# A change to a kernel

A Trainium2 kernel in raw Bass. Each change is traced through the code before it is run; then its result is given, and at the end why.

## The kernel

This version passes the check below.

~~~python
from contextlib import ExitStack
import numpy as np
import concourse.bass as bass
from concourse import mybir
F32 = mybir.dt.float32
F16 = mybir.dt.float16
I32 = mybir.dt.int32
ACT = mybir.ActivationFunctionType
ALU = mybir.AluOpType
P = 128
H_SCALE = 2.0 ** 8
W_SCALE = 2.0 ** 7
G_SCALE = H_SCALE * W_SCALE
EPS = 1e-5
WARM = 6
GATE_I, GATE_F, GATE_G, GATE_O = range(4)
BANKS = ((GATE_I, GATE_F), (GATE_G, GATE_O))
def build_program(nc, x, src, dst, rel, edge_w, wih, whh, bih, bhh, wl, bl, wr, rgcn_w, out):
    N, C = x.shape
    E = src.shape[0]
    T = E // N
    NR = rgcn_w.shape[0]
    K = N // P
    G = 4 * C
    HN = N // 2
    UN = 3
    IT = T // UN
    SLOTS = UN * K
    TILES = E // P
    ET = TILES // SLOTS
    assert C == P and T % UN == 0 and TILES % SLOTS == 0 and N == 512
    gate_table = [nc.dram_tensor(f"gate_table{l}", (N, 2 * G), F16, kind="Internal").ap() for l in range(2)]
    msg_table = nc.dram_tensor("msg_table", (N, NR * C), F32, kind="Internal").ap()
    msg_rows = msg_table.rearrange("n (r c) -> (n r) c", c=C)
    with ExitStack() as ctx:
        def sb(name, shape, dt):
            return ctx.enter_context(nc.sbuf_tensor(name, shape, dt))
        def sem(name):
            return ctx.enter_context(nc.semaphore(name))
        def pair(name):
            return [sem(f"{name}_{h}") for h in range(2)]
        gates = ctx.enter_context(nc.psum_tensor("gates", [P, 2, 2, 2 * HN], F32))
        work = ctx.enter_context(nc.psum_tensor("work", [P, 4, 512], F32))
        gate_bank = [gates[:, b // 2, b % 2, :] for b in range(4)]
        table_bank = [gate_bank, [work[:, b, :] for b in (0, 1, 3, 2)]]
        x_nodes = sb("x_nodes", [P, K, C], F32)
        wih_rows = [sb(f"wih_rows{l}", [P, 4, C], F32) for l in range(2)]
        whh_rows = [sb(f"whh_rows{l}", [P, 4, C], F32) for l in range(2)]
        lin_rows = sb("lin_rows", [P, 4, C], F32)
        bias_in = sb("bias_in", [1, 2, 2, G], F32)
        bias_sum = sb("bias_sum", [1, 2, G], F32)
        bias_hi = sb("bias_hi", [1, 2, G], F16)
        bias_lo = sb("bias_lo", [1, 2, G], F16)
        bl1_col = sb("bl1_col", [P, 1], F32)
        bl2_row = sb("bl2_row", [1, C], F32)
        rgcn_sb = sb("rgcn_sb", [P, NR, C], F32)
        src_by_node = sb("src_by_node", [P, K, T], I32)
        src_steps = sb("src_steps", [P, T, K], I32)
        src_edges = sb("src_edges", [P, TILES], I32)
        dst_edges = sb("dst_edges", [P, TILES], I32)
        rel_edges = sb("rel_edges", [P, TILES], I32)
        norm_edges = sb("norm_edges", [P, TILES], F32)
        dst_f = sb("dst_f", [P, TILES], F32)
        msg_index = sb("msg_index", [P, TILES], I32)
        index_now = sb("index_now", [P, SLOTS], I32)
        ident = sb("ident", [P, P], F32)
        ident_scaled = sb("ident_scaled", [P, P], F16)
        ones_row = sb("ones_row", [1, P], F32)
        ones16 = sb("ones16", [1, P], F16)
        zeros16 = sb("zeros16", [P, 512], F16)
        node_iota_i = sb("node_iota_i", [P, N], I32)
        node_iota = sb("node_iota", [P, N], F16)
        xT = sb("xT", [P, N], F32)
        wihT = [sb(f"wihT{l}", [P, G], F32) for l in range(2)]
        whh_hi = [sb(f"whh_hi{l}", [P, G], F16) for l in range(2)]
        whh_lo = [sb(f"whh_lo{l}", [P, G], F16) for l in range(2)]
        linT = sb("linT", [P, 4, C], F32)
        table_sb = sb("table_sb", [P, K, 2, G], F16)
        rows = sb("rows", [P, SLOTS, 2, G], F16)
        act_g = sb("act_g", [P, 2, HN], F32)
        act_if = sb("act_if", [P, 2, 2 * HN], F32)
        act_o = sb("act_o", [P, 2, HN], F32)
        tanh_c = sb("tanh_c", [P, 2, HN], F32)
        prod_ig = sb("prod_ig", [P, 2, HN], F32)
        prod_fc = sb("prod_fc", [P, 2, HN], F32)
        cell = sb("cell", [P, 2, HN], F32)
        h_full = sb("h_full", [P, 2, HN], F32)
        h_hi = sb("h_hi", [P, 2, HN], F16)
        h_lo = sb("h_lo", [P, 2, HN], F16)
        h1T = sb("h1T", [P, N], F32)
        y = sb("y", [P, K, C], F32)
        stats = sb("stats", [P, K, 6], F32)
        mean_var = sb("mean_var", [P, K, 2], F32)
        var_eps = sb("var_eps", [P, K], F32)
        std = sb("std", [P, K], F32)
        rstd = sb("rstd", [P, K], F32)
        x2 = sb("x2", [P, K, C], F32)
        x2T = sb("x2T", [P, N], F32)
        table2_sb = sb("table2_sb", [P, K, NR * C], F32)
        edge_rows = sb("edge_rows", [P, SLOTS, C], F32)
        msg_hi = sb("msg_hi", [P, SLOTS, C], F16)
        msg_lo = sb("msg_lo", [P, SLOTS, C], F16)
        dst_onehot = sb("dst_onehot", [P, SLOTS, N], F16)
        aggT = sb("aggT", [P, N], F32)
        result = sb("result", [P, K, C], F32)
        x_loaded = sem("x_loaded")
        wih_loaded = [sem(f"wih_loaded{l}") for l in range(2)]
        whh_loaded = [sem(f"whh_loaded{l}") for l in range(2)]
        bias_loaded = [sem(f"bias_loaded{l}") for l in range(2)]
        src_loaded = sem("src_loaded")
        lin_loaded = sem("lin_loaded")
        bl_loaded = sem("bl_loaded")
        rgcn_loaded = sem("rgcn_loaded")
        edges_loaded = sem("edges_loaded")
        ident_ready = sem("ident_ready")
        ident16_ready = sem("ident16_ready")
        iota_ready = sem("iota_ready")
        index_ready = sem("index_ready")
        edge_ready = sem("edge_ready")
        bias_ready = sem("bias_ready")
        turned = sem("turned")
        turned_act = sem("turned_act")
        turned_dve = sem("turned_dve")
        whh_ready = sem("whh_ready")
        lin_ready = sem("lin_ready")
        warm_ready = sem("warm_ready")
        projected = sem("projected")
        table_hi = sem("table_hi")
        table_lo = sem("table_lo")
        table_stored = sem("table_stored")
        rows_in = [sem(f"rows_in{s}") for s in range(SLOTS)]
        rows_free = pair("rows_free")
        index_staged = sem("index_staged")
        held = sem("held")
        gates0 = pair("gates0")
        gates1 = pair("gates1")
        if_ready = pair("if_ready")
        g_ready = pair("g_ready")
        o_ready = pair("o_ready")
        ig_ready = pair("ig_ready")
        fc_ready = pair("fc_ready")
        c_ready = pair("c_ready")
        tanh_ready = pair("tanh_ready")
        h_hi_ready = pair("h_hi_ready")
        h_full_ready = pair("h_full_ready")
        h_lo_ready = pair("h_lo_ready")
        sage_done = sem("sage_done")
        h1T_ready = sem("h1T_ready")
        ln = sem("ln")
        ln_std = sem("ln_std")
        x2_ready = sem("x2_ready")
        x2_turned = sem("x2_turned")
        x2T_ready = sem("x2T_ready")
        msg_projected = sem("msg_projected")
        msg_taken = sem("msg_taken")
        msg_stored = sem("msg_stored")
        msg_free = sem("msg_free")
        msg_hi_ready = sem("msg_hi_ready")
        msg_lo_ready = sem("msg_lo_ready")
        onehot_ready = sem("onehot_ready")
        agg_done = sem("agg_done")
        aggT_ready = sem("aggT_ready")
        agg_turned = sem("agg_turned")
        result_ready = sem("result_ready")
        result_stored = sem("result_stored")
        block = ctx.enter_context(nc.Block())
        @block.sync
        def _(sp):
            sp.dma_start(x_nodes[:, :, :], x.rearrange("(k p) c -> p k c", p=P)).then_inc(x_loaded, 16)
            sp.dma_start(bias_in[:, 0, 0, :], bih[0].rearrange("(a g) -> a g", a=1)).then_inc(bias_loaded[0], 16)
            sp.dma_start(whh_rows[0][:, :, :], whh[0].rearrange("(g p) c -> p g c", p=P)).then_inc(whh_loaded[0], 16)
            sp.dma_start(src_by_node[:, :, :], src.rearrange("(k p t) -> p k t", p=P, k=K)).then_inc(src_loaded, 16)
            sp.dma_start(wih_rows[1][:, :, :], wih[1].rearrange("(g p) c -> p g c", p=P)).then_inc(wih_loaded[1], 16)
            sp.dma_start(whh_rows[1][:, :, :], whh[1].rearrange("(g p) c -> p g c", p=P)).then_inc(whh_loaded[1], 16)
            sp.dma_start(bias_in[:, 1, 0, :], bih[1].rearrange("(a g) -> a g", a=1)).then_inc(bias_loaded[1], 16)
            sp.dma_start(bias_in[:, 1, 1, :], bhh[1].rearrange("(a g) -> a g", a=1)).then_inc(bias_loaded[1], 16)
            for l in range(2):
                sp.dma_start(lin_rows[:, 2 * l, :], wl[l]).then_inc(lin_loaded, 16)
                sp.dma_start(lin_rows[:, 2 * l + 1, :], wr[l]).then_inc(lin_loaded, 16)
            sp.dma_start(bl1_col[:, :], bl[0].rearrange("(p a) -> p a", a=1)).then_inc(bl_loaded, 16)
            sp.dma_start(bl2_row[:, :], bl[1].rearrange("(a c) -> a c", a=1)).then_inc(bl_loaded, 16)
            for k in range(K):
                sp.wait_ge(table_lo, k + 1)
                sp.dma_start(gate_table[0][k * P:(k + 1) * P, :],
                             table_sb[:, k, :, :].rearrange("p a g -> p (a g)")).then_inc(table_stored, 16)
            sp.dma_start(rgcn_sb[:, :, :], rgcn_w.rearrange("r i o -> i r o")).then_inc(rgcn_loaded, 16)
            for buf, a in ((src_edges, src), (dst_edges, dst), (rel_edges, rel), (norm_edges, edge_w)):
                sp.dma_start(buf[:, :], a.rearrange("(p t) -> p t", p=P)).then_inc(edges_loaded, 16)
            for k in range(K):
                sp.wait_ge(table_lo, K + k + 1)
                sp.dma_start(gate_table[1][k * P:(k + 1) * P, :],
                             table_sb[:, k, :, :].rearrange("p a g -> p (a g)")).then_inc(table_stored, 16)
            for k in range(K):
                sp.wait_ge(msg_taken, k + 1)
                sp.dma_start(msg_table[k * P:(k + 1) * P, :], table2_sb[:, k, :]).then_inc(msg_stored, 16)
            for k in range(K):
                sp.wait_ge(result_ready, k + 1)
                sp.dma_start(out[k * P:(k + 1) * P, :], result[:, k, :]).then_inc(result_stored, 16)
            sp.wait_ge(result_stored, 16 * K)
        @block.gpsimd
        def _(pool):
            def hold(semaphore, value):
                pool.wait_ge(semaphore, value)
                pool.sem_inc(held, 1)
            def stage(j, indices, staged):
                pool.tensor_copy(index_now[:, j * K:(j + 1) * K], indices).then_inc(index_staged, 1)
                hold(index_staged, staged)
            pool.memset(ident[:, :], 0.0).then_inc(ident_ready, 1)
            pool.wait_ge(ident_ready, 1)
            pool.affine_select(out=ident[:, :], in_=ident[:, :], compare_op=ALU.not_equal, fill=1.0, base=0,
                               pattern=[[-1, P]], channel_multiplier=1).then_inc(ident_ready, 1)
            pool.iota(node_iota_i[:, :], pattern=[[1, N]], base=0, channel_multiplier=0).then_inc(iota_ready, 1)
            for h in range(2):
                pool.sem_inc(rows_free[h], UN)
            pool.sem_inc(msg_lo_ready, SLOTS)
            pool.wait_ge(index_ready, 1)
            for l in range(2):
                pool.wait_ge(table_stored, 16 * K * (l + 1))
                with pool.Fori(0, IT) as i:
                    for j in range(UN):
                        for h in range(2):
                            hold(rows_free[h], i * UN + (l * T + j + 1))
                        stage(j, src_steps[:, bass.ds(i * UN + j, 1), :].rearrange("p t k -> p (t k)"),
                              i * UN + (l * T + j + 1))
                        for s in range(j * K, (j + 1) * K):
                            pool.indirect_dma_start(
                                rows[:, s, :, :].rearrange("p a g -> p (a g)"), None, gate_table[l],
                                bass.IndirectOffsetOnAxis(index_now[:, s:s + 1], axis=0)).then_inc(rows_in[s], 16)
            pool.wait_ge(edge_ready, 2)
            pool.wait_ge(msg_stored, 16 * K)
            with pool.Fori(0, ET) as i:
                for j in range(UN):
                    hold(msg_lo_ready, i * SLOTS + (j + 1) * K)
                    stage(j, msg_index[:, bass.ds(i * SLOTS + j * K, K)], i * UN + (2 * T + j + 1))
                    for s in range(j * K, (j + 1) * K):
                        pool.indirect_dma_start(
                            edge_rows[:, s, :], None, msg_rows,
                            bass.IndirectOffsetOnAxis(index_now[:, s:s + 1], axis=0)).then_inc(rows_in[s], 16)
        @block.scalar
        def _(act):
            act.dma_start(wih_rows[0][:, :, :], wih[0].rearrange("(g p) c -> p g c", p=P)).then_inc(wih_loaded[0], 16)
            act.dma_start(bias_in[:, 0, 1, :], bhh[0].rearrange("(a g) -> a g", a=1)).then_inc(bias_loaded[0], 16)
            act.preload_act_table(ACT.Sigmoid)
            def take(group, dest):
                act.wait_ge(turned, group + 1)
                act.activation(dest, work[:, group % 4, :], ACT.Copy).then_inc(turned_act, 1)
            def table_parts(l):
                if l == 1:
                    act.wait_ge(table_stored, 16 * K)
                for k in range(K):
                    act.wait_ge(projected, l * K + k + 1)
                    act.activation(table_sb[:, k, 0, :], table_bank[l][k], ACT.Copy).then_inc(table_hi, 1)
            take(0, xT[:, :])
            table_parts(0)
            take(3, wihT[1][:, :])
            act.wait_ge(turned, 6)
            for a, scale in enumerate((1 / H_SCALE, 1.0) * 2):
                act.activation(linT[:, a, :], work[:, 1, a * C:(a + 1) * C], ACT.Copy,
                               scale=scale).then_inc(lin_ready, 1)
            for l in range(2):
                with act.Fori(0, IT) as i:
                    for j in range(UN):
                        def count(more=0):
                            return i * UN + (l * T + j + 1 + more)
                        for h in range(2):
                            act.wait_ge(gates0[h], count())
                            act.activation(act_if[:, h, :], gates[:, h, 0, :], ACT.Sigmoid,
                                           scale=1 / G_SCALE).then_inc(if_ready[h], 1)
                            act.wait_ge(gates1[h], count())
                            act.activation(act_g[:, h, :], gates[:, h, 1, 0:HN], ACT.Tanh,
                                           scale=1 / G_SCALE).then_inc(g_ready[h], 1)
                            other = 1 - h
                            act.wait_ge(h_full_ready[other], count(l) if other else count())
                            act.activation(h_hi[:, other, :], h_full[:, other, :], ACT.Copy
                                           ).then_inc(h_hi_ready[other], 1)
                            act.activation(act_o[:, h, :], gates[:, h, 1, HN:], ACT.Sigmoid,
                                           scale=1 / G_SCALE).then_inc(o_ready[h], 1)
                            act.wait_ge(c_ready[h], count())
                            act.activation(tanh_c[:, h, :], cell[:, h, :], ACT.Tanh).then_inc(tanh_ready[h], 1)
                if l == 0:
                    act.wait_ge(bl_loaded, 32)
                    act.wait_ge(sage_done, 1)
                    act.activation(h1T[:, :], work[:, 2, :], ACT.Relu, bias=bl1_col[:, :]).then_inc(h1T_ready, 1)
                    table_parts(1)
            act.preload_act_table(ACT.Sqrt)
            def norm_std(which):
                act.wait_ge(ln, which * (2 * K + 3) + 2 * K + 2)
                act.activation(std[:, :], var_eps[:, :], ACT.Sqrt).then_inc(ln_std, 1)
            norm_std(0)
            act.wait_ge(x2_turned, 1)
            act.activation(x2T[:, :], work[:, 0, :], ACT.Copy).then_inc(x2T_ready, 1)
            for k in range(0, K, 2):
                act.wait_ge(msg_projected, k + 1)
                if k >= 2:
                    act.wait_ge(msg_taken, k)
                act.activation(table2_sb[:, k, :], gate_bank[k][:, 0:NR * C], ACT.Copy).then_inc(msg_taken, 1)
            with act.Fori(0, ET) as i:
                for s in range(SLOTS):
                    act.wait_ge(rows_in[s], i * 16 + 16 * (2 * IT + 1))
                    act.wait_ge(msg_free, i * SLOTS + (s + 1))
                    act.activation(msg_hi[:, s, :], edge_rows[:, s, :], ACT.Copy,
                                   scale=norm_edges[:, bass.ds(i * SLOTS + s, 1)]).then_inc(msg_hi_ready, 1)
            act.wait_ge(agg_done, 1)
            act.activation(aggT[:, :], work[:, 1, :], ACT.Relu).then_inc(aggT_ready, 1)
            norm_std(1)
        @block.vector
        def _(dve):
            def take(group, dest):
                dve.wait_ge(turned, group + 1)
                dve.tensor_copy(dest, work[:, group % 4, :]).then_inc(turned_dve, 1)
            def split_whh(group, l):
                dve.wait_ge(turned, group + 1)
                dve.tensor_scalar(whh_hi[l][:, :], work[:, group % 4, :], W_SCALE, None,
                                  op0=ALU.mult).then_inc(whh_ready, 1)
                dve.wait_ge(whh_ready, 2 * l + 1)
                dve.scalar_tensor_tensor(whh_lo[l][:, :], work[:, group % 4, :], W_SCALE, whh_hi[l][:, :],
                                         op0=ALU.mult, op1=ALU.subtract).then_inc(whh_ready, 1)
            def table_parts(l):
                for k in range(K):
                    dve.wait_ge(table_hi, l * K + k + 1)
                    dve.tensor_tensor(table_sb[:, k, 1, :], table_bank[l][k], table_sb[:, k, 0, :],
                                      ALU.subtract).then_inc(table_lo, 1)
            def zero_state(l):
                dve.memset(cell[:, :, :], 0.0)
                dve.memset(h_full[:, 1, :], 0.0).then_inc(h_full_ready[1], 1)
                dve.memset(h_hi[:, 0, :], 0.0).then_inc(h_hi_ready[0], 1)
                dve.memset(h_lo[:, 0, :], 0.0).then_inc(h_lo_ready[0], 1)
            def bias_parts(l):
                dve.wait_ge(bias_loaded[l], 32)
                dve.tensor_tensor(bias_sum[:, l, :], bias_in[:, l, 0, :], bias_in[:, l, 1, :],
                                  ALU.add).then_inc(bias_ready, 1)
                dve.wait_ge(bias_ready, 3 * l + 1)
                dve.tensor_copy(bias_hi[:, l, :], bias_sum[:, l, :]).then_inc(bias_ready, 1)
                dve.wait_ge(bias_ready, 3 * l + 2)
                dve.tensor_tensor(bias_lo[:, l, :], bias_sum[:, l, :], bias_hi[:, l, :],
                                  ALU.subtract).then_inc(bias_ready, 1)
            dve.memset(zeros16[:, :], 0.0).then_inc(warm_ready, 1)
            dve.memset(ones16[:, :], 1.0)
            dve.memset(ones_row[:, :], 1.0)
            bias_parts(0)
            take(1, wihT[0][:, :])
            dve.wait_ge(ident_ready, 2)
            dve.tensor_scalar(ident_scaled[:, :], ident[:, :], G_SCALE, None, op0=ALU.mult).then_inc(ident16_ready, 1)
            dve.wait_ge(src_loaded, 16)
            dve.tensor_copy(src_steps[:, :, :].rearrange("p t k -> p k t"), src_by_node[:, :, :]).then_inc(index_ready, 1)
            zero_state(0)
            table_parts(0)
            split_whh(2, 0)
            split_whh(4, 1)
            bias_parts(1)
            dve.wait_ge(iota_ready, 1)
            dve.tensor_copy(node_iota[:, :], node_iota_i[:, :])
            dve.wait_ge(edges_loaded, 64)
            dve.tensor_copy(dst_f[:, :], dst_edges[:, :]).then_inc(edge_ready, 1)
            dve.scalar_tensor_tensor(msg_index[:, :], src_edges[:, :], float(NR), rel_edges[:, :],
                                     op0=ALU.mult, op1=ALU.add).then_inc(edge_ready, 1)
            for l in range(2):
                if l == 1:
                    zero_state(1)
                with dve.Fori(0, IT) as i:
                    for j in range(UN):
                        def count(more=0):
                            return i * UN + (l * T + j + 1 + more)
                        for h in range(2):
                            other = 1 - h
                            dve.wait_ge(if_ready[h], count())
                            dve.tensor_tensor(prod_fc[:, h, :], act_if[:, h, HN:], cell[:, h, :],
                                              ALU.mult).then_inc(fc_ready[h], 1)
                            dve.wait_ge(g_ready[h], count())
                            dve.tensor_tensor(prod_ig[:, h, :], act_if[:, h, 0:HN], act_g[:, h, :],
                                              ALU.mult).then_inc(ig_ready[h], 1)
                            dve.wait_ge(h_hi_ready[other], count() if other else count(l + 1))
                            dve.tensor_tensor(h_lo[:, other, :], h_full[:, other, :], h_hi[:, other, :],
                                              ALU.subtract).then_inc(h_lo_ready[other], 1)
                            dve.wait_ge(fc_ready[h], count())
                            dve.wait_ge(ig_ready[h], count())
                            dve.tensor_tensor(cell[:, h, :], prod_ig[:, h, :], prod_fc[:, h, :],
                                              ALU.add).then_inc(c_ready[h], 1)
                            dve.wait_ge(o_ready[h], count(1))
                            dve.wait_ge(tanh_ready[h], count())
                            dve.scalar_tensor_tensor(h_full[:, h, :], act_o[:, h, :], H_SCALE, tanh_c[:, h, :],
                                                     op0=ALU.mult, op1=ALU.mult).then_inc(h_full_ready[h], 1)
                if l == 0:
                    table_parts(1)
            steps = [0]
            def link(ins):
                steps[0] += 1
                ins.then_inc(ln, 1)
            def layer_norm(which, summand, residual, dest, ready):
                link(dve.tensor_tensor(y[:, :, :], summand, residual, ALU.add))
                dve.wait_ge(ln, steps[0])
                for k in range(K):
                    link(dve.bn_stats(stats[:, k, :], y[:, k, :]))
                for k in range(K):
                    dve.wait_ge(ln, steps[0] - K + 1)
                    link(dve.bn_aggr(mean_var[:, k, :], stats[:, k, :]))
                dve.wait_ge(ln, steps[0])
                link(dve.tensor_scalar(var_eps[:, :], mean_var[:, :, 1], EPS, None, op0=ALU.add))
                dve.wait_ge(ln_std, which + 1)
                link(dve.reciprocal(rstd[:, :], std[:, :]))
                dve.wait_ge(ln, steps[0])
                for k in range(K):
                    dve.tensor_scalar(dest[:, k, :], y[:, k, :], mean_var[:, k, 0:1], rstd[:, k:k + 1],
                                      op0=ALU.subtract, op1=ALU.mult).then_inc(ready, 1)
            dve.wait_ge(sage_done, 2)
            layer_norm(0, work[:, 3, :].rearrange("p (k c) -> p k c", k=K), x_nodes[:, :, :], x2, x2_ready)
            for k in range(1, K, 2):
                dve.wait_ge(msg_projected, k + 1)
                dve.wait_ge(msg_taken, k)
                dve.tensor_copy(table2_sb[:, k, :], gate_bank[k][:, 0:NR * C]).then_inc(msg_taken, 1)
            with dve.Fori(0, ET) as i:
                for s in range(SLOTS):
                    dve.wait_ge(msg_free, i * SLOTS + (s + 1))
                    dve.tensor_scalar(dst_onehot[:, s, :], node_iota[:, :], dst_f[:, bass.ds(i * SLOTS + s, 1)], None,
                                      op0=ALU.is_equal).then_inc(onehot_ready, 1)
                    dve.wait_ge(msg_hi_ready, i * SLOTS + (s + 1))
                    dve.scalar_tensor_tensor(msg_lo[:, s, :], edge_rows[:, s, :],
                                             norm_edges[:, bass.ds(i * SLOTS + s, 1)], msg_hi[:, s, :],
                                             op0=ALU.mult, op1=ALU.subtract
                                             ).then_inc(msg_lo_ready, 1)
            dve.wait_ge(agg_turned, 1)
            layer_norm(1, work[:, 2, :].rearrange("p (k c) -> p k c", k=K), x2[:, :, :], result, result_ready)
        @block.tensor
        def _(pe):
            def turn(group, blocks):
                for b, a in enumerate(blocks):
                    mm = pe.transpose(work[:, group % 4, b * P:(b + 1) * P], a, ident[:, :])
                mm.then_inc(turned, 1)
            def add_bias(l, k):
                pe.matmul(table_bank[l][k], ones16[:, :], bias_hi[:, l, :], start=True, stop=False,
                          skip_group_check=True)
                pe.matmul(table_bank[l][k], ones16[:, :], bias_lo[:, l, :], start=False, stop=False,
                          skip_group_check=True)
            def project(l, inT, k):
                pe.matmul(table_bank[l][k], inT[:, k * P:(k + 1) * P], wihT[l][:, :], start=False, stop=True,
                          skip_group_check=True).then_inc(projected, 1)
            def keep_warm(bank, n):
                for _ in range(n):
                    pe.matmul(bank, zeros16[:, 0:P], zeros16[:, :], start=True, stop=True)
            pe.wait_ge(warm_ready, 1)
            keep_warm(work[:, 3, :], WARM)
            pe.wait_ge(ident_ready, 2)
            pe.wait_ge(x_loaded, 16)
            turn(0, [x_nodes[:, k, :] for k in range(K)])
            pe.wait_ge(wih_loaded[0], 16)
            turn(1, [wih_rows[0][:, g, :] for g in range(4)])
            keep_warm(gate_bank[3], WARM)
            pe.wait_ge(bias_ready, 3)
            for k in range(K):
                add_bias(0, k)
            pe.wait_ge(turned_act, 1)
            pe.wait_ge(turned_dve, 1)
            for k in range(K):
                project(0, xT, k)
            pe.wait_ge(whh_loaded[0], 16)
            turn(2, [whh_rows[0][:, g, :] for g in range(4)])
            pe.wait_ge(wih_loaded[1], 16)
            turn(3, [wih_rows[1][:, g, :] for g in range(4)])
            pe.wait_ge(whh_loaded[1], 16)
            turn(4, [whh_rows[1][:, g, :] for g in range(4)])
            pe.wait_ge(lin_loaded, 64)
            turn(5, [lin_rows[:, g, :] for g in range(4)])
            pe.wait_ge(whh_ready, 4)
            pe.wait_ge(bias_ready, 6)
            pe.wait_ge(lin_ready, 4)
            for k in range(K - 1):
                add_bias(1, k)
            pe.matmul(work[:, 2, :], linT[:, 1, :], xT[:, :], start=True, stop=False, skip_group_check=True)
            for h in range(2):
                pe.sem_inc(o_ready[h], 1)
            pe.wait_ge(ident16_ready, 1)
            pe.wait_ge(table_lo, K)
            for l in range(2):
                with pe.Fori(0, IT) as i:
                    for j in range(UN):
                        def count(more=0):
                            return i * UN + (l * T + j + 1 + more)
                        for h in range(2):
                            for k in (2 * h, 2 * h + 1):
                                pe.wait_ge(rows_in[j * K + k], i * 16 + 16 * (l * IT + 1))
                            pe.wait_ge(o_ready[h], count())
                            for b in range(2):
                                for q, gate in enumerate(BANKS[b]):
                                    for k in range(2):
                                        for part in range(2):
                                            mm = pe.matmul(
                                                gates[:, h, b, q * HN + k * P:q * HN + (k + 1) * P],
                                                rows[:, j * K + 2 * h + k, part, gate * P:(gate + 1) * P],
                                                ident_scaled[:, :], start=(q == 0 and k == 0 and part == 0),
                                                stop=False, skip_group_check=True)
                            mm.then_inc(rows_free[h], 1)
                            def products(b, weights, state, last=False):
                                for q, gate in enumerate(BANKS[b]):
                                    for w in weights:
                                        mm = pe.matmul(gates[:, h, b, q * HN:(q + 1) * HN],
                                                       w[:, gate * P:(gate + 1) * P], state[:, h, :],
                                                       start=False, stop=last and q == 1, skip_group_check=True)
                                return mm
                            hi, lo = whh_hi[l], whh_lo[l]
                            pe.wait_ge(h_hi_ready[h], count() if h else count(l))
                            products(0, (hi, lo), h_hi)
                            pe.wait_ge(h_lo_ready[h], count() if h else count(l))
                            products(0, (hi,), h_lo, True).then_inc(gates0[h], 1)
                            products(1, (hi, lo), h_hi)
                            products(1, (hi,), h_lo, True).then_inc(gates1[h], 1)
                h_now = h_full[:, :, :].rearrange("p h n -> p (h n)")
                pe.wait_ge(o_ready[0], T * (l + 1) + 1)
                keep_warm(gate_bank[0], 2 * WARM)
                pe.wait_ge(h_full_ready[0], T * (l + 1))
                pe.wait_ge(h_full_ready[1], (T + 1) * (l + 1))
                if l == 0:
                    pe.matmul(work[:, 2, :], linT[:, 0, :], h_now, start=False, stop=True,
                              skip_group_check=True).then_inc(sage_done, 1)
                    keep_warm(gate_bank[0], WARM // 2)
                    pe.wait_ge(h1T_ready, 1)
                    for k in range(K - 1):
                        project(1, h1T, k)
                    add_bias(1, K - 1)
                    project(1, h1T, K - 1)
                    pe.wait_ge(bl_loaded, 32)
                    pe.wait_ge(table_lo, 2 * K)
                    for k in range(K):
                        o = work[:, 3, k * P:(k + 1) * P]
                        pe.matmul(o, h1T[:, k * P:(k + 1) * P], linT[:, 3, :], start=(k == 0), stop=False,
                                  skip_group_check=True)
                        pe.matmul(o, ones_row[:, :], bl2_row[:, :], start=False, stop=False,
                                  skip_group_check=True)
                else:
                    for k in range(K):
                        mm = pe.matmul(work[:, 3, k * P:(k + 1) * P], h_now[:, k * P:(k + 1) * P], linT[:, 2, :],
                                       start=False, stop=(k == K - 1), skip_group_check=True)
                    mm.then_inc(sage_done, 1)
                    keep_warm(gate_bank[0], 2 * WARM)
            for k in range(K):
                pe.wait_ge(x2_ready, k + 1)
                mm = pe.transpose(work[:, 0, k * P:(k + 1) * P], x2[:, k, :], ident[:, :])
            mm.then_inc(x2_turned, 1)
            pe.wait_ge(x2T_ready, 1)
            pe.wait_ge(rgcn_loaded, 16)
            for k in range(K):
                pe.matmul(gate_bank[k][:, 0:NR * C], x2T[:, k * P:(k + 1) * P],
                          rgcn_sb[:, :, :].rearrange("p r c -> p (r c)"), start=True, stop=True).then_inc(msg_projected, 1)
            pe.sem_inc(msg_free, SLOTS)
            pe.matmul(work[:, 1, :], zeros16[:, 0:P], zeros16[:, :], start=True, stop=False, skip_group_check=True)
            with pe.Fori(0, ET) as i:
                for s in range(SLOTS):
                    pe.wait_ge(msg_hi_ready, i * SLOTS + (s + 1))
                    pe.wait_ge(onehot_ready, i * SLOTS + (s + 1))
                    pe.matmul(work[:, 1, :], msg_hi[:, s, :], dst_onehot[:, s, :], start=False, stop=False,
                              skip_group_check=True)
                    pe.wait_ge(msg_lo_ready, i * SLOTS + (SLOTS + s + 1))
                    pe.matmul(work[:, 1, :], msg_lo[:, s, :], dst_onehot[:, s, :], start=False, stop=False,
                              skip_group_check=True).then_inc(msg_free, 1)
            pe.matmul(work[:, 1, :], zeros16[:, 0:P], zeros16[:, :], start=False, stop=True,
                      skip_group_check=True).then_inc(agg_done, 1)
            pe.wait_ge(aggT_ready, 1)
            for k in range(K):
                mm = pe.transpose(work[:, 2, k * P:(k + 1) * P], aggT[:, k * P:(k + 1) * P], ident[:, :])
            mm.then_inc(agg_turned, 1)
_LSTM = ["wih", "whh", "bih", "bhh", "wl", "bl", "wr"]
_INS = (["x", "src", "dst", "edge_type_3", "edge_weight"]
        + [f"L0_gnn_conv{l}_{w}" for l in (1, 2) for w in _LSTM] + ["L1_gnn_weight"])
def kernel(**inputs):
    import concourse.bacc as _bacc
    from concourse.bass_utils import run_bass_kernel_spmd as _run
    nc = _bacc.Bacc("TRN2", target_bir_lowering=False, num_devices=1)
    arrays, aps = {}, {}
    for name in _INS:
        a = np.ascontiguousarray(inputs[name])
        arrays[f"in_{name}"] = a
        aps[name] = nc.dram_tensor(f"in_{name}", a.shape, mybir.dt.from_np(a.dtype), kind="ExternalInput").ap()
    out = nc.dram_tensor("out", inputs["x"].shape, F32, kind="ExternalOutput").ap()
    both = {w: [aps[f"L0_gnn_conv{l}_{w}"] for l in (1, 2)] for w in _LSTM}
    build_program(nc, aps["x"], aps["src"], aps["dst"], aps["edge_type_3"], aps["edge_weight"],
                  both["wih"], both["whh"], both["bih"], both["bhh"], both["wl"], both["bl"], both["wr"],
                  aps["L1_gnn_weight"], out)
    r = _run(nc, [arrays], core_ids=[0])
    return r.results[0]["out"]
~~~

## The check

Each version is built for the chip and then run in the instruction-level simulator with its race detector on. The run must end, and the outputs must be finite and agree with the reference within bounds. A version can fail by a data race, a semaphore race, a deadlock, NaN or inf, wrong values, a read of memory that it has not written, or a refusal by the build. The simulator fills memory that was never written with NaN and refuses most reads of bytes that still belong to an earlier tile.

## Change 1, to the kernel above

~~~diff
--- before.py
+++ after.py
@@ -27,11 +27,25 @@
     IT = T // UN
     SLOTS = UN * K
     TILES = E // P
-    ET = TILES // SLOTS
-    assert C == P and T % UN == 0 and TILES % SLOTS == 0 and N == 512
+    ROUND = "GGPGGGPGGPG"
+    ROUNDS = 4
+    order, seen = [], {"G": 0, "P": 0}
+    for kind in ROUND * ROUNDS:
+        order.append((kind == "P", seen[kind]))
+        seen[kind] += 1
+    NM, NG, NPE = len(order), seen["G"], seen["P"]
+    ET = TILES // NM
+    PT = ET * NPE
+    GT = ET * NG
+    MS = NM // 2
+    GS = NG // 2
+    BATCH = NPE // 2
+    NB = NR * K
+    assert C == P and T % UN == 0 and TILES % NM == 0 and N == G and MS <= 2 * SLOTS
     gate_table = [nc.dram_tensor(f"gate_table{l}", (N, 2 * G), F16, kind="Internal").ap() for l in range(2)]
     msg_table = nc.dram_tensor("msg_table", (N, NR * C), F32, kind="Internal").ap()
     msg_rows = msg_table.rearrange("n (r c) -> (n r) c", c=C)
+    code_table = nc.dram_tensor("code_table", (PT, P), F16, kind="Internal").ap()
     with ExitStack() as ctx:
         def sb(name, shape, dt):
             return ctx.enter_context(nc.sbuf_tensor(name, shape, dt))
@@ -56,13 +70,19 @@
         rgcn_sb = sb("rgcn_sb", [P, NR, C], F32)
         src_by_node = sb("src_by_node", [P, K, T], I32)
         src_steps = sb("src_steps", [P, T, K], I32)
-        src_edges = sb("src_edges", [P, TILES], I32)
-        dst_edges = sb("dst_edges", [P, TILES], I32)
-        rel_edges = sb("rel_edges", [P, TILES], I32)
+        src_edges = sb("src_edges", [P, GT], I32)
+        rel_edges = sb("rel_edges", [P, GT], I32)
+        msg_index = sb("msg_index", [P, GT], I32)
+        src_tiles = sb("src_tiles", [PT, P], I32)
+        rel_tiles = sb("rel_tiles", [PT, P], I32)
+        code_tiles = sb("code_tiles", [PT, P], F16)
+        dst_tiles = sb("dst_tiles", [PT, P], I32)
+        dst_tiles_f = sb("dst_tiles_f", [PT, P], F32)
+        norm_tiles = sb("norm_tiles", [PT, P], F32)
+        dst_edges = sb("dst_edges", [P, GT], I32)
         norm_edges = sb("norm_edges", [P, TILES], F32)
         dst_f = sb("dst_f", [P, TILES], F32)
-        msg_index = sb("msg_index", [P, TILES], I32)
-        index_now = sb("index_now", [P, SLOTS], I32)
+        index_now = sb("index_now", [P, GS], I32)
         ident = sb("ident", [P, P], F32)
         ident_scaled = sb("ident_scaled", [P, P], F16)
         ones_row = sb("ones_row", [1, P], F32)
@@ -70,6 +90,8 @@
         zeros16 = sb("zeros16", [P, 512], F16)
         node_iota_i = sb("node_iota_i", [P, N], I32)
         node_iota = sb("node_iota", [P, N], F16)
+        block_iota_i = sb("block_iota_i", [P, NB], I32)
+        block_iota = sb("block_iota", [P, NB], F32)
         xT = sb("xT", [P, N], F32)
         wihT = [sb(f"wihT{l}", [P, G], F32) for l in range(2)]
         whh_hi = [sb(f"whh_hi{l}", [P, G], F16) for l in range(2)]
@@ -97,10 +119,14 @@
         x2 = sb("x2", [P, K, C], F32)
         x2T = sb("x2T", [P, N], F32)
         table2_sb = sb("table2_sb", [P, K, NR * C], F32)
-        edge_rows = sb("edge_rows", [P, SLOTS, C], F32)
-        msg_hi = sb("msg_hi", [P, SLOTS, C], F16)
-        msg_lo = sb("msg_lo", [P, SLOTS, C], F16)
-        dst_onehot = sb("dst_onehot", [P, SLOTS, N], F16)
+        table2_hi = sb("table2_hi", [P, K, NR * C], F16)
+        table2_lo = sb("table2_lo", [P, K, NR * C], F16)
+        edge_rows = sb("edge_rows", [P, GS, C], F32)
+        msg_hi = sb("msg_hi", [P, MS, C], F16)
+        msg_lo = sb("msg_lo", [P, MS, C], F16)
+        dst_onehot = [rows[:, s // 2, s % 2, :] for s in range(MS)]
+        code = sb("code", [P, (PT + BATCH) * P], F16)
+        code_onehot = sb("code_onehot", [P, 2, NB, BATCH * P], F16)
         aggT = sb("aggT", [P, N], F32)
         result = sb("result", [P, K, C], F32)
         x_loaded = sem("x_loaded")
@@ -112,6 +138,11 @@
         bl_loaded = sem("bl_loaded")
         rgcn_loaded = sem("rgcn_loaded")
         edges_loaded = sem("edges_loaded")
+        tiles_turned = sem("tiles_turned")
+        tiles_taken = sem("tiles_taken")
+        code_computed = sem("code_computed")
+        code_stored = sem("code_stored")
+        code_loaded = sem("code_loaded")
         ident_ready = sem("ident_ready")
         ident16_ready = sem("ident16_ready")
         iota_ready = sem("iota_ready")
@@ -154,6 +185,11 @@
         msg_projected = sem("msg_projected")
         msg_taken = sem("msg_taken")
         msg_stored = sem("msg_stored")
+        table2_hi_ready = sem("table2_hi_ready")
+        table2_lo_ready = sem("table2_lo_ready")
+        edge_rows_in = [sem(f"edge_rows_in{s}") for s in range(GS)]
+        code_onehot_ready = sem("code_onehot_ready")
+        pe_gathered = sem("pe_gathered")
         msg_free = sem("msg_free")
         msg_hi_ready = sem("msg_hi_ready")
         msg_lo_ready = sem("msg_lo_ready")
@@ -163,6 +199,12 @@
         agg_turned = sem("agg_turned")
         result_ready = sem("result_ready")
         result_stored = sem("result_stored")
+        def edge_column(i, m):
+            by_pe, n = order[m]
+            return bass.ds(i * NPE + n if by_pe else i * NG + (PT + n), 1)
+        def unscaled(m):
+            by_pe, n = order[m]
+            return gate_bank[n % 4][:, 0:C] if by_pe else edge_rows[:, n % GS, :]
         block = ctx.enter_context(nc.Block())
         @block.sync
         def _(sp):
@@ -184,8 +226,17 @@
                 sp.dma_start(gate_table[0][k * P:(k + 1) * P, :],
                              table_sb[:, k, :, :].rearrange("p a g -> p (a g)")).then_inc(table_stored, 16)
             sp.dma_start(rgcn_sb[:, :, :], rgcn_w.rearrange("r i o -> i r o")).then_inc(rgcn_loaded, 16)
-            for buf, a in ((src_edges, src), (dst_edges, dst), (rel_edges, rel), (norm_edges, edge_w)):
-                sp.dma_start(buf[:, :], a.rearrange("(p t) -> p t", p=P)).then_inc(edges_loaded, 16)
+            for buf, a in ((src_tiles, src), (rel_tiles, rel), (dst_tiles, dst), (norm_tiles, edge_w)):
+                sp.dma_start(buf[:, :], a[0:PT * P].rearrange("(t p) -> t p", p=P)).then_inc(edges_loaded, 16)
+            for buf, a in ((src_edges, src), (rel_edges, rel)):
+                sp.dma_start(buf[:, :], a[PT * P:].rearrange("(p t) -> p t", p=P)).then_inc(edges_loaded, 16)
+            for buf, a in ((dst_edges[:, :], dst), (norm_edges[:, PT:], edge_w)):
+                sp.dma_start(buf, a[PT * P:].rearrange("(p t) -> p t", p=P)).then_inc(edges_loaded, 16)
+            sp.wait_ge(code_computed, 1)
+            sp.dma_start(code_table, code_tiles[:, :]).then_inc(code_stored, 16)
+            sp.wait_ge(code_stored, 16)
+            sp.dma_start(code[:, 0:PT * P], code_table.rearrange("t p -> (t p)").partition_broadcast(P)
+                         ).then_inc(code_loaded, 16)
             for k in range(K):
                 sp.wait_ge(table_lo, K + k + 1)
                 sp.dma_start(gate_table[1][k * P:(k + 1) * P, :],
@@ -210,9 +261,10 @@
             pool.affine_select(out=ident[:, :], in_=ident[:, :], compare_op=ALU.not_equal, fill=1.0, base=0,
                                pattern=[[-1, P]], channel_multiplier=1).then_inc(ident_ready, 1)
             pool.iota(node_iota_i[:, :], pattern=[[1, N]], base=0, channel_multiplier=0).then_inc(iota_ready, 1)
+            pool.iota(block_iota_i[:, :], pattern=[[P, NB]], base=0, channel_multiplier=1).then_inc(iota_ready, 1)
             for h in range(2):
                 pool.sem_inc(rows_free[h], UN)
-            pool.sem_inc(msg_lo_ready, SLOTS)
+            pool.sem_inc(msg_lo_ready, NM)
             pool.wait_ge(index_ready, 1)
             for l in range(2):
                 pool.wait_ge(table_stored, 16 * K * (l + 1))
@@ -226,16 +278,21 @@
                             pool.indirect_dma_start(
                                 rows[:, s, :, :].rearrange("p a g -> p (a g)"), None, gate_table[l],
                                 bass.IndirectOffsetOnAxis(index_now[:, s:s + 1], axis=0)).then_inc(rows_in[s], 16)
-            pool.wait_ge(edge_ready, 2)
+            pool.wait_ge(edge_ready, 4)
             pool.wait_ge(msg_stored, 16 * K)
+            position = [m for m, (by_pe, _) in enumerate(order) if not by_pe]
             with pool.Fori(0, ET) as i:
-                for j in range(UN):
-                    hold(msg_lo_ready, i * SLOTS + (j + 1) * K)
-                    stage(j, msg_index[:, bass.ds(i * SLOTS + j * K, K)], i * UN + (2 * T + j + 1))
-                    for s in range(j * K, (j + 1) * K):
+                for j in range(NG // K):
+                    before = position[(j * K + K - 1 + NG - GS) % NG]
+                    hold(msg_lo_ready, i * NM + (before + 1 + (NM if j * K >= GS else 0)))
+                    s = j * K % GS
+                    pool.tensor_copy(index_now[:, s:s + K], msg_index[:, bass.ds(i * NG + j * K, K)]
+                                     ).then_inc(index_staged, 1)
+                    hold(index_staged, i * (NG // K) + (2 * T + j + 1))
+                    for s in range(s, s + K):
                         pool.indirect_dma_start(
                             edge_rows[:, s, :], None, msg_rows,
-                            bass.IndirectOffsetOnAxis(index_now[:, s:s + 1], axis=0)).then_inc(rows_in[s], 16)
+                            bass.IndirectOffsetOnAxis(index_now[:, s:s + 1], axis=0)).then_inc(edge_rows_in[s], 16)
         @block.scalar
         def _(act):
             act.dma_start(wih_rows[0][:, :, :], wih[0].rearrange("(g p) c -> p g c", p=P)).then_inc(wih_loaded[0], 16)
@@ -294,12 +351,18 @@
                 if k >= 2:
                     act.wait_ge(msg_taken, k)
                 act.activation(table2_sb[:, k, :], gate_bank[k][:, 0:NR * C], ACT.Copy).then_inc(msg_taken, 1)
+            for k in range(K):
+                act.wait_ge(msg_taken, k + 1)
+                act.activation(table2_hi[:, k, :], table2_sb[:, k, :], ACT.Copy).then_inc(table2_hi_ready, 1)
             with act.Fori(0, ET) as i:
-                for s in range(SLOTS):
-                    act.wait_ge(rows_in[s], i * 16 + 16 * (2 * IT + 1))
-                    act.wait_ge(msg_free, i * SLOTS + (s + 1))
-                    act.activation(msg_hi[:, s, :], edge_rows[:, s, :], ACT.Copy,
-                                   scale=norm_edges[:, bass.ds(i * SLOTS + s, 1)]).then_inc(msg_hi_ready, 1)
+                for m, (by_pe, n) in enumerate(order):
+                    if by_pe:
+                        act.wait_ge(pe_gathered, i * NPE + (n + 2))
+                    else:
+                        act.wait_ge(edge_rows_in[n % GS], i * (16 * (NG // GS)) + 16 * (n // GS + 1))
+                    act.wait_ge(msg_free, i * NM + (m + 1))
+                    act.activation(msg_hi[:, m % MS, :], unscaled(m), ACT.Copy,
+                                   scale=norm_edges[:, edge_column(i, m)]).then_inc(msg_hi_ready, 1)
             act.wait_ge(agg_done, 1)
             act.activation(aggT[:, :], work[:, 1, :], ACT.Relu).then_inc(aggT_ready, 1)
             norm_std(1)
@@ -348,15 +411,30 @@
             split_whh(2, 0)
             split_whh(4, 1)
             bias_parts(1)
-            dve.wait_ge(iota_ready, 1)
+            dve.wait_ge(iota_ready, 2)
             dve.tensor_copy(node_iota[:, :], node_iota_i[:, :])
-            dve.wait_ge(edges_loaded, 64)
-            dve.tensor_copy(dst_f[:, :], dst_edges[:, :]).then_inc(edge_ready, 1)
+            dve.tensor_copy(block_iota[:, :], block_iota_i[:, :]).then_inc(edge_ready, 1)
+            dve.memset(code[:, PT * P:], 0.0)
+            dve.wait_ge(edges_loaded, 128)
+            dve.scalar_tensor_tensor(code_tiles[:, :], rel_tiles[:, :], float(N), src_tiles[:, :],
+                                     op0=ALU.mult, op1=ALU.add).then_inc(code_computed, 1)
+            dve.tensor_copy(dst_f[:, PT:], dst_edges[:, :]).then_inc(edge_ready, 1)
+            dve.tensor_copy(dst_tiles_f[:, :], dst_tiles[:, :]).then_inc(edge_ready, 1)
             dve.scalar_tensor_tensor(msg_index[:, :], src_edges[:, :], float(NR), rel_edges[:, :],
                                      op0=ALU.mult, op1=ALU.add).then_inc(edge_ready, 1)
+            def build_code(first, batch, b):
+                dve.tensor_scalar(code_onehot[:, batch, b, :], code[:, first], block_iota[:, b:b + 1], None,
+                                  op0=ALU.is_equal).then_inc(code_onehot_ready, 1)
             for l in range(2):
                 if l == 1:
                     zero_state(1)
+                    dve.wait_ge(tiles_turned, 1)
+                    dve.tensor_copy(dst_f[:, 0:PT], gate_bank[0][:, 0:PT]).then_inc(tiles_taken, 1)
+                    dve.tensor_copy(norm_edges[:, 0:PT], gate_bank[0][:, PT:2 * PT]).then_inc(tiles_taken, 1)
+                    dve.wait_ge(edge_ready, 4)
+                    dve.wait_ge(code_loaded, 16)
+                    for b in range(NB):
+                        build_code(slice(0, BATCH * P), 0, b)
                 with dve.Fori(0, IT) as i:
                     for j in range(UN):
                         def count(more=0):
@@ -408,16 +486,24 @@
                 dve.wait_ge(msg_projected, k + 1)
                 dve.wait_ge(msg_taken, k)
                 dve.tensor_copy(table2_sb[:, k, :], gate_bank[k][:, 0:NR * C]).then_inc(msg_taken, 1)
+            for k in range(K):
+                dve.wait_ge(table2_hi_ready, k + 1)
+                dve.tensor_tensor(table2_lo[:, k, :], table2_sb[:, k, :], table2_hi[:, k, :],
+                                  ALU.subtract).then_inc(table2_lo_ready, 1)
             with dve.Fori(0, ET) as i:
-                for s in range(SLOTS):
-                    dve.wait_ge(msg_free, i * SLOTS + (s + 1))
-                    dve.tensor_scalar(dst_onehot[:, s, :], node_iota[:, :], dst_f[:, bass.ds(i * SLOTS + s, 1)], None,
+                for m in range(NM):
+                    dve.wait_ge(msg_free, i * NM + (m + 1))
+                    dve.tensor_scalar(dst_onehot[m % MS], node_iota[:, :], dst_f[:, edge_column(i, m)], None,
                                       op0=ALU.is_equal).then_inc(onehot_ready, 1)
-                    dve.wait_ge(msg_hi_ready, i * SLOTS + (s + 1))
-                    dve.scalar_tensor_tensor(msg_lo[:, s, :], edge_rows[:, s, :],
-                                             norm_edges[:, bass.ds(i * SLOTS + s, 1)], msg_hi[:, s, :],
-                                             op0=ALU.mult, op1=ALU.subtract
+                    dve.wait_ge(msg_hi_ready, i * NM + (m + 1))
+                    dve.scalar_tensor_tensor(msg_lo[:, m % MS, :], unscaled(m), norm_edges[:, edge_column(i, m)],
+                                             msg_hi[:, m % MS, :], op0=ALU.mult, op1=ALU.subtract
                                              ).then_inc(msg_lo_ready, 1)
+                    half, b = m // MS, m % MS
+                    if b == 0:
+                        dve.wait_ge(pe_gathered, i * NPE + (half * BATCH + 1))
+                    if b < NB:
+                        build_code(bass.ds(i * (NPE * P) + (half + 1) * BATCH * P, BATCH * P), 1 - half, b)
             dve.wait_ge(agg_turned, 1)
             layer_norm(1, work[:, 2, :].rearrange("p (k c) -> p k c", k=K), x2[:, :, :], result, result_ready)
         @block.tensor
@@ -517,6 +603,10 @@
                         project(1, h1T, k)
                     add_bias(1, K - 1)
                     project(1, h1T, K - 1)
+                    pe.wait_ge(edge_ready, 4)
+                    pe.transpose(gate_bank[0][:, 0:PT], dst_tiles_f[:, :], ident[0:PT, 0:PT])
+                    pe.transpose(gate_bank[0][:, PT:2 * PT], norm_tiles[:, :], ident[0:PT, 0:PT]
+                                 ).then_inc(tiles_turned, 1)
                     pe.wait_ge(bl_loaded, 32)
                     pe.wait_ge(table_lo, 2 * K)
                     for k in range(K):
@@ -525,6 +615,7 @@
                                   skip_group_check=True)
                         pe.matmul(o, ones_row[:, :], bl2_row[:, :], start=False, stop=False,
                                   skip_group_check=True)
+                    pe.wait_ge(tiles_taken, 2)
                 else:
                     for k in range(K):
                         mm = pe.matmul(work[:, 3, k * P:(k + 1) * P], h_now[:, k * P:(k + 1) * P], linT[:, 2, :],
@@ -540,16 +631,29 @@
             for k in range(K):
                 pe.matmul(gate_bank[k][:, 0:NR * C], x2T[:, k * P:(k + 1) * P],
                           rgcn_sb[:, :, :].rearrange("p r c -> p (r c)"), start=True, stop=True).then_inc(msg_projected, 1)
-            pe.sem_inc(msg_free, SLOTS)
+            pe.sem_inc(msg_free, MS)
+            pe.sem_inc(pe_gathered, 1)
             pe.matmul(work[:, 1, :], zeros16[:, 0:P], zeros16[:, :], start=True, stop=False, skip_group_check=True)
+            pe.wait_ge(table2_lo_ready, K)
             with pe.Fori(0, ET) as i:
-                for s in range(SLOTS):
-                    pe.wait_ge(msg_hi_ready, i * SLOTS + (s + 1))
-                    pe.wait_ge(onehot_ready, i * SLOTS + (s + 1))
-                    pe.matmul(work[:, 1, :], msg_hi[:, s, :], dst_onehot[:, s, :], start=False, stop=False,
+                for m in range(NM):
+                    by_pe, n = order[(m + 2) % NM]
+                    if by_pe:
+                        batch, e = divmod(n, BATCH)
+                        pe.wait_ge(code_onehot_ready, i * (2 * NB) + (batch + 1) * NB)
+                        for b in range(NB):
+                            r, k = divmod(b, K)
+                            for part, table in enumerate((table2_hi, table2_lo)):
+                                mm = pe.matmul(gate_bank[n % 4][:, 0:C], code_onehot[:, batch, b, e * P:(e + 1) * P],
+                                               table[:, k, r * C:(r + 1) * C], start=(b == 0 and part == 0),
+                                               stop=(b == NB - 1 and part == 1))
+                        mm.then_inc(pe_gathered, 1)
+                    pe.wait_ge(msg_hi_ready, i * NM + (m + 1))
+                    pe.wait_ge(onehot_ready, i * NM + (m + 1))
+                    pe.matmul(work[:, 1, :], msg_hi[:, m % MS, :], dst_onehot[m % MS], start=False, stop=False,
                               skip_group_check=True)
-                    pe.wait_ge(msg_lo_ready, i * SLOTS + (SLOTS + s + 1))
-                    pe.matmul(work[:, 1, :], msg_lo[:, s, :], dst_onehot[:, s, :], start=False, stop=False,
+                    pe.wait_ge(msg_lo_ready, i * NM + (NM + m + 1))
+                    pe.matmul(work[:, 1, :], msg_lo[:, m % MS, :], dst_onehot[m % MS], start=False, stop=False,
                               skip_group_check=True).then_inc(msg_free, 1)
             pe.matmul(work[:, 1, :], zeros16[:, 0:P], zeros16[:, :], start=False, stop=True,
                       skip_group_check=True).then_inc(agg_done, 1)
~~~

### Trace

1. Hunks in order.
- Constants: `ROUND`, `order`, NM, NG, NPE, MS, GS, BATCH, NB; a new assert; DRAM `code_table`.
- SBUF: tile and edge index buffers split, `index_now` has GS columns, block iotas, `table2_hi/lo`, `edge_rows` of GS slots, `msg_hi/lo` of MS slots, `dst_onehot` aliased onto `rows`, `code`, `code_onehot`.
- Semaphores: tiles, code, table2, `edge_rows_in`, `code_onehot_ready`, `pe_gathered`.
- SP: eight edge loads and a code round trip through DRAM.
- Pool: a second iota, new gather loop.
- ACT: high split of table2, message loop by `order`.
- DVE: code computation, tile copies out of PSUM, low split, one-hot builds.
- PE: two transposes into `gate_bank[0]`, gathers by matmul into the gate banks.

2. Numbers. One ROUND has 8 G and 3 P, so NM=44, NG=32, NPE=12, MS=22, GS=16, BATCH=6. P sits at positions 2, 6, 9, 13, 17, 20, 24, ..., 42. The assert needs T to be a multiple of 33; the shape of `src` is not printed. UN=3 and a round of 11 fit T=33: TILES=132, ET=3, PT=36, GT=96. `edge_type_3` suggests NR=3, so NB=12; neither is printed outright.

3. Does SBUF hold this? `code_onehot` is 2*12*768*2 = 36864 bytes, `code` 42*128*2 = 10752, `rows` 24576, `edge_rows` 8192, `msg_hi/lo` 11264, table2 in three forms 12288. Everything else comes to roughly 96 KB, for about 200 KB against about 208 KiB usable (the Trainium skill's SBUF page: about 208 KiB after the DMA scratch). It fits with some 12 KB to spare at NR=3; NR=4 would exceed it. This rests on the unseen NR.

4. Edge loads. Eight DMAs of 16 each meet `dve.wait_ge(edges_loaded, 128)`. The first PT*P edges go as `(t p) -> t p` on 36 partitions, the remaining 12288 as `(p t)` with 96 columns. `norm_edges[:, PT:]` comes by DMA, `[:, 0:PT]` from DVE. `edge_column` gives i*12+n for P and i*32+36+n for G; the last G column is 64+36+31=131, inside 132.

5. Code values: `rel*512 + src` is at most 1535, exact in F16. Block b = r*4+k is compared with b*128+p = r*512+k*128+p, and PE uses `divmod(b, K)` with `table[:, k, r*C:...]`: consistent. SP waits `code_computed`, stores, waits `code_stored` 16, then loads: the dependent DMA waits on the full completion count, as the DMA page requires. DVE waits `code_loaded` 16 before its first build. The padding columns get the memset, disjoint from the DMA.

6. Does SP's new wait block a cycle? `code_computed` needs `edges_loaded`, already issued on SP, plus DVE's prologue: `table_parts(0)`, `split_whh`, biases, iota. None needs the later SP stores. `iota_ready` reaches 2 because Pool issues both iotas before its waits. No cycle.

7. Transposes. `dst_tiles_f` [36,128] with `ident[0:PT, 0:PT]` gives [128,36]; the legal contraction is over 36 partitions. PE waits `edge_ready` 4, whose last increments follow `edges_loaded` 128 on DVE, so `norm_tiles` is also landed. Bank `gate_bank[0]`: ACT's last read of it precedes the `o_ready[0]` that PE waited for. The second transpose may clear bits in the bank, but by the PSUM page only bits go, not data. DVE waits `tiles_turned`, copies twice, and PE waits `tiles_taken` 2 before layer 2 writes that bank. DVE reaches that copy after `table_parts(1)`, whose projections are all issued before the transposes: no deadlock.

8. `rows` as one-hots. MS=22 uses `rows[:, 0..10, :, :]`. DVE writes first after `sage_done` 2, which follows PE's last read of `rows`, and PE had waited for every `rows_in`. Ordered.

9. Table split. ACT waits `msg_taken` k+1 for each k, DVE waits `table2_hi_ready`, PE waits `table2_lo_ready` K. That also closes every read of the projection in the gate banks before a gather overwrites them.

10. Pool loop. j=0: `before = position[19]`, the previous iteration's user of slot 3. At i=0 the seed of 44 lets it through; at i=1 the threshold 44+before+1 means that message finished in iteration 0. j=4: `position[3]` plus NM, this iteration's first users. `index_staged` goes to 2T+8i+j+1, matching one increment per group. `edge_rows_in[s]` gets 32 per iteration; ACT waits 32i+16 or 32i+32. The slot is refilled only after DVE's `msg_lo`, itself after ACT's `msg_hi_ready`, so both readers are done and the index columns are free.

11. PE lookahead. At trip m it gathers `order[(m+2) % NM]`; m=42 and 43 wrap to positions 0 and 1, both G, so no P is taken from the wrong iteration. `pe_gathered` starts at 1; P n of iteration i brings it to 12i+n+2, ACT's threshold. Is `gate_bank[n%4]` reused too early? P n is gathered after PE waited `msg_lo_ready` for position p_n-3, and p_(n-4) lies at least 14 before p_n. Both ACT and DVE are then finished with that bank. For n=0 at i=1 the previous user is n=8, long consumed. ACT and DVE do not read one bank together, since DVE waits `msg_hi_ready`.

12. `code_onehot`. The prologue builds batch 0: count 12. Half 0 builds batch 1 at m=0..11: 24i+24, PE's threshold for batch 1. Half 1 builds the next batch 0 at m=22..33: 24(i+1)+12, again PE's threshold. Overwrites: half 0 waits 12i+1, all earlier gathers; half 1 waits 12i+7, the six of batch 0. In the last trip the slice covers exactly columns PT*P to (PT+6)*P, zeroed.

13. Deadlock in that loop? DVE at m=22 wants n=5, gathered at PE trip 18, which needs messages up to 17 only. PE at trip 22 wants batch 1, built by DVE m=11. ACT at m=2 wants n=0, gathered at PE trip 0 before PE waits on `msg_hi`. `msg_free` seeded with 22 matches slots m%22, and 44 is twice 22. All progress.

14. Operands: `msg_lo` has one PSUM tensor input and SBUF others, legal for VectorE; the ACT scale is a [P,1] pointer; Pool touches no PSUM. The gathered F16 high and low pair keeps near-fp32 values, so the error stays small.

15. Weighing. No ordering fault or count error emerged. The riskiest new access is the gather into `gate_bank[n % 4]`, closed by `pe.wait_ge(msg_lo_ready, i * NM + (NM + m + 1))`. What remains is the unprinted NR and T, which could turn into a build refusal. The forecast is a pass.

Verdict before the run: it passes the check (chance of passing: 83 in 100).

### Result

The version passed the check.

## Why change 1 passed

A near version failed with a data race:

~~~text
PsumBankConflict: PSUM bank conflict (core 0): DVE READ(gates) and the earlier Activation READ(gates) both use PSUM bank 3, partitions 0-31, and nothing orders them: the earlier instruction is Activation instruction #685 and engine DVE is only synchronized with Activation instructions through #681.
Prior Instruction I-731 : ACT Activation wait:S[msg_projected]>=4 out=[dt.float16@table2_hi_set+1152:[[1536, 128], [1, 384]]] in=[dt.float32@gates_set+1536:[[2048, 128], [1, 384]], 0, 1, 0] func=ActivationFunctionType.Copy  update:S[table2_hi_ready]++1
[cut]
~~~

From that version to this one:

~~~diff
--- before.py
+++ after.py
@@ -353,6 +353,6 @@
                 act.activation(table2_sb[:, k, :], gate_bank[k][:, 0:NR * C], ACT.Copy).then_inc(msg_taken, 1)
             for k in range(K):
-                act.wait_ge(msg_projected, k + 1)
-                act.activation(table2_hi[:, k, :], gate_bank[k][:, 0:NR * C], ACT.Copy).then_inc(table2_hi_ready, 1)
+                act.wait_ge(msg_taken, k + 1)
+                act.activation(table2_hi[:, k, :], table2_sb[:, k, :], ACT.Copy).then_inc(table2_hi_ready, 1)
             with act.Fori(0, ET) as i:
                 for m, (by_pe, n) in enumerate(order):
@@ -489,5 +489,5 @@
             for k in range(K):
                 dve.wait_ge(table2_hi_ready, k + 1)
-                dve.tensor_tensor(table2_lo[:, k, :], gate_bank[k][:, 0:NR * C], table2_hi[:, k, :],
+                dve.tensor_tensor(table2_lo[:, k, :], table2_sb[:, k, :], table2_hi[:, k, :],
                                   ALU.subtract).then_inc(table2_lo_ready, 1)
             with dve.Fori(0, ET) as i:
~~~

The easiest place to break was the split of the projected table. After the matmuls, ACT copies banks 0 and 2 into `table2_sb` and DVE copies banks 1 and 3. Their order comes from `msg_taken`.

In the near version ACT read `gate_bank[k]` again for `table2_hi` on `act.wait_ge(msg_projected, k + 1)`, which does not wait for DVE's copy. Its run reports bank 3. I-731 writes `table2_hi_set+1152`, which is 3 × 384, so it is the k=3 split and NR is 3. DVE is synchronized only through #681, four short of #685. That fits ACT's k=2 copy followed by four splits. The DVE side is therefore likely its k=3 `tensor_copy`, released by `dve.wait_ge(msg_taken, k)`; the later subtract waits for `table2_hi_ready`, 4 at k=3.

The rule is stated by the message and by the PSUM page of the Trainium skill: two engines may not use one bank and quadrant at once, two reads included.

This version's `act.activation(table2_hi[:, k, :], table2_sb[:, k, :], ACT.Copy)` reads SBUF, so that bank access is gone. `act.wait_ge(msg_taken, k + 1)` orders the read after the copy that filled it. In the gather loop, DVE's wait on `msg_hi_ready` puts its read of a gate bank after ACT's.

The trace in hindsight. Step 9 decided it, by quoting the `msg_taken` wait ahead of `table2_hi`, but only for the gathers that follow. It did not ask whether ACT and DVE could read a projection bank together, which is what broke the near version. Step 11 asked that for the gather banks and closed it.

One clause is false, without effect on the verdict: step 6 says that Pool issues both iotas before its waits, but `pool.wait_ge(ident_ready, 1)` stands before them, and Pool's own memset meets it. The recounts hold: position[19], the spacing of at least 14, 24i+24, and the space total, which at NR=3 and T=33 comes to 200340 of about 212,800 bytes.

NR and T were guessed in steps 2 and 3. The near message's 384 columns give NR=3, and the pass settles that the assert and the allocation succeed; T=33 itself is not printed. Nothing here was run on a chip.

To carry over. When a change adds a second reader of a PSUM bank on another engine, check that a wait orders the two reads; a wait on the matmul that filled the bank does not order ACT against DVE.
